# A change to a kernel

A Trainium2 kernel in Tile for eight cores. Each change is traced through the code before it is run; then its result is given, and at the end why.

## The inputs

From the reference program:

~~~python
kernel_name = 'mk_adj_resnorm_d4_adj_r2_e2d566'
~~~

The reference program's inputs, by name, type and shape, before any split over the cores:

~~~text
x: bfloat16 [4096, 128]
adj: bfloat16 [4096, 4096]
L0_gnn_W_in: bfloat16 [128, 128]
L0_gnn_W_out: bfloat16 [128, 128]
L1_gnn_t: bfloat16 [1]
L1_gnn_alpha: bfloat16 [1]
L1_gnn_W: bfloat16 [128, 128]
L1_gnn_b: bfloat16 [128]
L2_gnn_W0: bfloat16 [3, 128, 128]
L2_gnn_b0: bfloat16 [128]
L2_gnn_W1: bfloat16 [3, 128, 128]
L2_gnn_b1: bfloat16 [128]
L3_gnn_beta1: bfloat16 [1]
L3_gnn_beta2: bfloat16 [1]
~~~

## The kernel

This version passes the check below.

~~~python
import heapq
from concourse import mybir
import concourse.bass as bass
from concourse.masks import make_identity
F32 = mybir.dt.float32
BF = mybir.dt.bfloat16
OP = mybir.AluOpType
ACT = mybir.ActivationFunctionType
AX = mybir.AxisListType
NC = 8
N = 4096
R = N // NC
H = 128
NT = R // 128
EPS = 1e-5
SHIFT = 20.0
BETA_MAX = 18.0
PIECE = 0.53
LAND = {2: 1.8, 3: 2.6}
def input_shard_spec():
    return {"adj": (("core_a", "core_b", "hbm"), None)}
def kernel(tc, ins, outs):
    nc = tc.nc
    with tc.sbuf_pool(name="persist", bufs=1) as sb, tc.sbuf_pool(name="work", bufs=4) as wk, \
            tc.psum_pool(name="psum", bufs=1) as ps:
        _body(tc, nc, ins, outs, sb, wk, ps)
class Line:
    def __init__(self):
        self.now, self.n, self.heap, self.free = 0.0, 0, [], {}
    def push(self, gen, at, rank=1, want=None, n=None):
        if n is None:
            self.n += 1
            n = self.n
        heapq.heappush(self.heap, (at, rank, n, gen, want))
    def add(self, gen, after=0.0):
        self.push(gen, self.now + after)
    def run(self):
        while self.heap:
            self.now, rank, n, gen, want = heapq.heappop(self.heap)
            if want:
                free = self.free.get(want[0], 0.0)
                if free > self.now + 1e-6:
                    self.push(gen, free, rank, want, n)
                    continue
                self.free[want[0]] = self.now + want[1]
            try:
                step = next(gen)
            except StopIteration:
                continue
            if isinstance(step, tuple):
                self.push(gen, self.now, step[2], step[:2])
            else:
                self.push(gen, self.now + step)
def on(engine, hop):
    def run(us, issue, wait=True, rank=0):
        yield (engine, us, rank)
        issue()
        if wait:
            yield us + hop
    return run
V, S, T, G = on("V", 0.14), on("S", 0.16), on("T", 0.17), on("G", 0.22)
def _body(tc, nc, ins, outs, sb, wk, ps):
    ps2 = tc.psum_pool(name="psum_small", bufs=1)
    psq = ps2.__enter__()
    adj, x = ins["adj"], ins["x"]
    ve, ac, pe, gp = nc.vector, nc.scalar, nc.tensor, nc.gpsimd
    def acc(name, dt=F32, w=512):
        return ps.tile([128, w], dt, name=name, tag="acc", bufs=4)
    def pq_(name, dt=F32, w=512):
        return psq.tile([128, w], dt, name=name, tag="pq", bufs=3)
    def tp_(name, dt=BF, w=512):
        return psq.tile([128, w], dt, name=name, tag="tp", bufs=1)
    A2 = [sb.tile([128, 2, NT, R], BF, name=f"A{q}") for q in range(NT)]
    A = [A2[c // 2][:, c % 2] for c in range(NC)]
    AT = sb.tile([128, NT, NC, R], BF, name="AT")
    X0 = sb.tile([128, NC, NT, H], BF, name="X0")
    xo = sb.tile([128, NT, H], BF, name="xo")
    ident = sb.tile([128, 128], BF, name="ident")
    make_identity(nc, ident[:])
    for c in range(NC):
        if c == 1:
            pid = nc.sync.partition_id()
            nc.sync.dma_start(out=xo[:], in_=x[bass.ds(pid * R, R), :].rearrange("(p t) f -> p t f", t=NT))
        if c == 0:
            for u in range(0, NT, 2):
                nc.sync.dma_start(out=A[0][:, u:u + 2, :],
                                  in_=adj[:, 0:R].rearrange("(p t) j -> p t j", t=NT)[:, u:u + 2, :])
            continue
        if c == NC - 2:
            nc.sync.dma_start(out=X0[:], in_=x.rearrange("(c p t) f -> p c t f", c=NC, t=NT))
        nc.sync.dma_start(out=A[c],
                          in_=adj[:, c * R:(c + 1) * R].rearrange("(p t) j -> p t j", t=NT))
    def wload(name, ap):
        w = sb.tile([128, H], BF, name=name)
        nc.sync.dma_start(out=w[:], in_=ap)
        return w
    Win = wload("Win", ins["L0_gnn_W_in"][:, :])
    Wout = wload("Wout", ins["L0_gnn_W_out"][:, :])
    W1n = wload("W1n", ins["L1_gnn_W"][:, :])
    sc = sb.tile([128, 3], BF, name="sc")
    for i, nm in enumerate(["L1_gnn_alpha", "L3_gnn_beta1", "L3_gnn_beta2"]):
        nc.sync.dma_start(out=sc[:, i:i + 1], in_=ins[nm][:].unsqueeze(0).to_broadcast([128, 1]))
    b1bc = wload("b1bc", ins["L1_gnn_b"][:].unsqueeze(0).to_broadcast([128, H]))
    Wc = [[wload(f"Wc{l}{k}", ins[f"L2_gnn_W{l}"][k, :, :]) for k in range(3)] for l in range(2)]
    cb = []
    for l in range(2):
        t = sb.tile([128, H], BF, name=f"cb{l}")
        gp.memset(t[:], 0.0)
        nc.sync.dma_start(out=t[0:1, :], in_=ins[f"L2_gnn_b{l}"][:].unsqueeze(0))
        cb.append(t)
    ones = sb.tile([128, 128], BF, name="ones")
    gp.memset(ones[:], 1.0)
    mhalf = sb.tile([128, 2], F32, name="mhalf")
    gp.memset(mhalf[:], -0.5)
    def gbuf(name):
        return [sb.tile([128, NC, 258], BF, name=f"{name}{q}") for q in range(NT)]
    ga, gb_, gc = (gbuf(n) for n in ("ga", "gb", "gc"))
    G1, G2, GT, GH, GT2 = ([g[:, :, 0:H] for g in l] for l in (ga, gb_, gc, ga, gb_))
    GA = [[g[:] for g in l] for l in (gc, ga)]
    FO = [g[:, :, 0:2 * H].rearrange("p c (t f) -> p c t f", t=2) for g in gb_[:2]]
    PA = sb.tile([128, NC, R + 8], BF, name="PA")
    RA = sb.tile([128, NC, R + 8], BF, name="RA")
    nsem = 1 + 4 * 8
    with tc.collective(replica_groups=[list(range(NC))],
                       shared_outs=[g[:] for g in ga + gb_ + gc + [RA]], sems=nsem) as cc:
        semi = iter(cc.sems)
        link = [cc, semi]
        line = Line()
        arrive = {}
        def send(dst, src, key=None):
            if key is not None:
                arrive[key] = line.now + LAND[len(key[0])]
            cc, semi = link
            s = next(semi)
            inc = cc.remote_dma_broadcast_einops(dst, src, remote_sem=s, repeat="R p f -> S p R f")
            cc.wait_inc(s, inc, acquire=[dst])
        rs = sb.tile([128, NT, NC], F32, name="rs")
        with tc.manual_schedule(engines={mybir.EngineType.PE, mybir.EngineType.DVE, mybir.EngineType.Activation}):
            warm = acc("warm")
            for _ in range(16):
                pe.matmul(warm[:, 0:128], lhsT=ident[:], rhs=ident[:], start=True, stop=True)
            yps = {}
            def l0_mm(it, c):
                if it not in yps:
                    yps[it] = acc(f"yp{it}")
                for q in range(NT):
                    pe.matmul(yps[it][:, 0:128], lhsT=X0[:, c, q, :], rhs=AT[:, q, c, it * 128:(it + 1) * 128],
                              start=(q, c) == (0, 0), stop=(q, c) == (NT - 1, NC - 1))
            for c in range(NC):
                if c == NC - 1:
                    for k in range(NC - 1):
                        l0_mm(0, k)
                pts = [(tp_ if t == 3 else pq_)(f"pt{c}_{t}", BF) for t in range(NT)]
                if c == 0:
                    for t in range(NT):
                        for it in range(2):
                            pe.transpose(pts[t][:, it * 128:(it + 1) * 128], A[c][:, it, t:R:NT], ident[:])
                for t in range(NT):
                    pt = pts[t]
                    for it in range(2 if c == 0 else 0, NT):
                        pe.transpose(pt[:, it * 128:(it + 1) * 128], A[c][:, it, t:R:NT], ident[:])
                    csl = PA[:, c, R + 2 * t:R + 2 * t + 2].bitcast(F32)
                    if t % 2:
                        ac.activation(AT[:, t, c, :], pt[:], ACT.Copy, accum_out=csl)
                    else:
                        ve.tensor_scalar(AT[:, t, c, :], pt[:], 1.0, None, op0=OP.mult, op1=OP.add, accum_out=csl)
                pp = acc(f"pp{c}")
                for it in range(NT):
                    pe.matmul(pp[:], lhsT=xo[:, it, :], rhs=A[c][:, it, :], start=it == 0, stop=it == NT - 1)
                ac.activation(PA[:, c, 0:R], pp[:], ACT.Copy)
                for t in range(NT):
                    junk = wk.tile([128, R], BF, name="junk", bufs=2)
                    ve.tensor_scalar(junk[:], A[c][:, t, :], 1.0, None, op0=OP.mult, op1=OP.add,
                                     accum_out=rs[:, t, c:c + 1])
        s = next(semi)
        inc = cc.remote_dma_broadcast_einops(RA[:], PA[:], remote_sem=s, rearrange="R p S f -> S p R f")
        cc.wait_inc(s, inc, acquire=[RA[:]])
        scf = sb.tile([128, 3], F32, name="scf")
        ve.tensor_copy(out=scf[:], in_=sc[:])
        alpha = scf[:, 0:1]
        om_alpha = sb.tile([128, 1], F32, name="om_alpha")
        ve.tensor_scalar(om_alpha[:], alpha, -1.0, 1.0, op0=OP.mult, op1=OP.add)
        deg = sb.tile([128, NT], F32, name="deg")
        ve.tensor_reduce(deg[:], rs[:], axis=AX.X, op=OP.add)
        def guarded_recip(dst, d, cmp, tag):
            z = wk.tile([128, NT], F32, name=f"z{tag}")
            ve.tensor_scalar(z[:], d, 0.0, None, op0=cmp)
            u = wk.tile([128, NT], F32, name=f"u{tag}")
            if cmp == OP.is_le:
                ve.scalar_tensor_tensor(u[:], d, 0.0, z[:], op0=OP.max, op1=OP.add)
            else:
                ve.tensor_tensor(u[:], d, z[:], op=OP.add)
            ve.reciprocal(dst, u[:])
            return z
        rrow = sb.tile([128, NT], F32, name="rrow")
        guarded_recip(rrow[:], deg[:], OP.is_le, "r")
        inv1 = sb.tile([128, NT], F32, name="inv1")
        od = sb.tile([128, NT], F32, name="od")
        ve.tensor_scalar(od[:], deg[:], alpha, om_alpha[:], op0=OP.mult, op1=OP.add)
        z1 = guarded_recip(inv1[:], od[:], OP.is_equal, "o")
        ve.tensor_scalar(z1[:], z1[:], -1.0, 1.0, op0=OP.mult, op1=OP.add)
        ve.tensor_tensor(inv1[:], inv1[:], z1[:], op=OP.mult)
        cdeg = sb.tile([128, NT], F32, name="cdeg")
        ve.tensor_reduce(cdeg[:], RA[:, :, R:R + 8].bitcast(F32).rearrange("p r t -> p t r"), axis=AX.X, op=OP.add)
        rcol = sb.tile([128, NT], F32, name="rcol")
        guarded_recip(rcol[:], cdeg[:], OP.is_le, "c")
        def ln_stats(v, mv):
            st = wk.tile([128, 6], F32, name="st")
            yield from V(0.2, lambda: ve.bn_stats(st[:], v))
            yield from V(0.08, lambda: ve.bn_aggr(mv, st[:]))
        def layernorm(v, dst):
            mv = wk.tile([128, 2], F32, name="mv")
            yield from ln_stats(v, mv[:])
            va = wk.tile([128, 1], F32, name="va")
            yield from V(0.07, lambda: ve.tensor_scalar(va[:], mv[:, 1:2], EPS, None, op0=OP.add))
            rstd = wk.tile([128, 1], F32, name="rstd")
            yield from G(0.51, lambda: gp.tensor_tensor(rstd[:], va[:], mhalf[:, 0:1], op=OP.pow))
            yield from V(0.26, lambda: ve.tensor_scalar(dst, v, mv[:, 0:1], rstd[:], op0=OP.subtract, op1=OP.mult))
        def transposed(dst, src, scale=None):
            p = tp_("tp", BF, 128)[:, 0:128]
            yield from T(0.07, lambda: pe.transpose(p, src, ident[:]))
            kw = {} if scale is None else {"scale": scale}
            yield from S(0.2, lambda: ac.activation(dst, p, ACT.Copy, **kw))
        X1 = sb.tile([128, NT, H], BF, name="X1")
        X1T = sb.tile([128, NT, 128], BF, name="X1T")
        W1T = sb.tile([128, H], BF, name="W1T")
        def l0_main():
            line.add(transposed(W1T[:], W1n[:]))
            for it in range(NT):
                for c in range(NC - 1 if it == 0 else 0, NC):
                    yield from T(PIECE / 2, lambda: l0_mm(it, c), False, 1)
                line.add(l0_tail(it, yps[it]), PIECE / 2 + 0.17)
            yield from main()
        def l0_tail(it, yp):
            yT = wk.tile([128, 128], BF, name="yT")
            yield from S(0.25, lambda: ac.activation(yT[:], yp[:, 0:128], ACT.Copy))
            p1 = pq_("p1")
            yield from T(0.07, lambda: pe.matmul(p1[:, 0:128], lhsT=yT[:], rhs=Win[:], start=True, stop=True))
            v = wk.tile([128, H], F32, name="v0")
            yield from V(0.26, lambda: ve.scalar_tensor_tensor(v[:], p1[:, 0:128], rrow[:, it:it + 1], xo[:, it, :],
                                                               op0=OP.mult, op1=OP.add), False)
            while line.now < 4.0:
                yield 0.1
            p2 = pq_("p2")
            def out_side():
                for r in range(NC):
                    pe.matmul(p2[:, 0:128], lhsT=RA[:, r, it:R:NT], rhs=Wout[:], start=r == 0, stop=r == NC - 1)
            yield from T(0.55, out_side)
            v2 = wk.tile([128, H], F32, name="v2")
            yield from V(0.26, lambda: ve.scalar_tensor_tensor(v2[:], p2[:, 0:128], rcol[:, it:it + 1], v[:],
                                                               op0=OP.mult, op1=OP.add))
            yield from layernorm(v2[:], X1[:, it, :])
            send(G1[it], X1[:, it, :], ("G1", it))
            yield from transposed(X1T[:, it, :], X1[:, it, :], om_alpha[:])
        def prod(G, key, tag, feat_major, emit, pre=None):
            p = [acc(f"{tag}{it}") for it in range(NT)]
            todo = {it: list(range(NT)) for it in range(NT)}
            pq = {}
            while todo:
                pick = [(it, q) for it in todo for q in todo[it] if line.now >= arrive.get((key, q), 1e9)]
                if not pick:
                    yield 0.05
                    continue
                it, q = pick[0]
                first, last = len(todo[it]) == NT, len(todo[it]) == 1
                todo[it].remove(q)
                if last and pre:
                    pq[it] = pq_("pq")[:, 0:128]
                    yield from T(0.14, lambda: pre(it, pq[it]), False, 1)
                def some(cs):
                    for c in cs:
                        a = AT[:, q, c, it * 128:(it + 1) * 128]
                        g = G[q][:, c, :]
                        pe.matmul(p[it][:, 0:128], lhsT=g if feat_major else a, rhs=a if feat_major else g,
                                  start=first and c == 0, stop=last and c == NC - 1)
                for c in range(0, NC, 4):
                    yield from T(PIECE / 2, lambda: some(range(c, c + 4)), False, 1)
                if last:
                    del todo[it]
                    line.add(emit(it, p[it], pq.get(it)), PIECE / 2 + 0.17)
                else:
                    yield PIECE / 2 - 0.1
        X2 = sb.tile([128, NT, H], BF, name="X2")
        X2T = sb.tile([128, NT, 128], BF, name="X2T")
        def pre1(it, pq):
            pe.matmul(pq, lhsT=X1T[:, it, :], rhs=W1T[:], start=True, stop=False)
        def emit1(it, p, pq):
            y = wk.tile([128, 128], BF, name="y1")
            yield from S(0.25, lambda: ac.activation(y[:], p[:, 0:128], ACT.Copy, scale=alpha))
            yield from T(0.07, lambda: pe.matmul(pq, lhsT=y[:], rhs=W1T[:], start=False, stop=True))
            v = wk.tile([128, H], F32, name="v0")
            yield from V(0.26, lambda: ve.scalar_tensor_tensor(v[:], pq, inv1[:, it:it + 1], b1bc[:],
                                                               op0=OP.mult, op1=OP.add))
            v2 = wk.tile([128, H], F32, name="v2")
            yield from V(0.2, lambda: ve.scalar_tensor_tensor(v2[:], v[:], 0.0, X1[:, it, :], op0=OP.max, op1=OP.add))
            yield from layernorm(v2[:], X2[:, it, :])
            send(G2[it], X2[:, it, :], ("G2", it))
            yield from transposed(X2T[:, it, :], X2[:, it, :])
        Hh = sb.tile([128, NT, H], BF, name="Hh")
        HhT = sb.tile([128, NT, 128], BF, name="HhT")
        def cheb(l, Gin, kin, Gt, kt, xT, tail):
            T1 = sb.tile([128, NT, H], BF, name=f"T1_{l}")
            T1T = sb.tile([128, NT, 128], BF, name=f"T1T_{l}")
            def emit_a(it, p, _):
                yield from V(0.26, lambda: ve.tensor_copy(out=T1[:, it, :], in_=p[:, 0:128]))
                send(Gt[it], T1[:, it, :], (kt, it))
                yield from transposed(T1T[:, it, :], T1[:, it, :])
            def pre_b(it, pq):
                pe.matmul(pq, lhsT=ones[:], rhs=cb[l][:], start=True, stop=False)
                pe.matmul(pq, lhsT=xT[:, it, :], rhs=Wc[l][0][:], start=False, stop=False)
                pe.matmul(pq, lhsT=T1T[:, it, :], rhs=Wc[l][1][:], start=False, stop=False)
            def emit_b(it, p, pq):
                t2 = wk.tile([128, 128], BF, name="t2")
                yield from V(0.26, lambda: ve.scalar_tensor_tensor(t2[:], p[:, 0:128], 2.0, xT[:, it, :],
                                                                   op0=OP.mult, op1=OP.subtract))
                yield from T(0.07, lambda: pe.matmul(pq, lhsT=t2[:], rhs=Wc[l][2][:], start=False, stop=True))
                line.add(elu_exp(pq, e := wk.tile([128, H], F32, name="ee")))
                yield from tail(it, pq, e, p)
            def elu_exp(pq, e):
                m = wk.tile([128, H], F32, name="em")
                yield from S(0.25, lambda: ac.activation(m[:], pq, ACT.Relu, scale=-1.0))
                yield from S(0.2, lambda: ac.activation(e[:], m[:], ACT.Exp, scale=-1.0), False)
            yield from prod(Gin, kin, f"ca{l}_", False, emit_a)
            yield from prod(Gt, kt, f"cb{l}_", True, emit_b, pre_b)
        def tail_h(it, pq, e, p):
            r = wk.tile([128, H], F32, name="er")
            yield from V(0.26, lambda: ve.tensor_scalar(r[:], pq, 0.0, -1.0, op0=OP.max, op1=OP.add))
            yield 0.22
            yield from V(0.25, lambda: ve.tensor_tensor(Hh[:, it, :], e[:], r[:], op=OP.add))
            send(GH[it], Hh[:, it, :], ("GH", it))
            yield from transposed(HhT[:, it, :], Hh[:, it, :])
        XN = [sb.tile([128, NT, 258], BF, name=f"XN{l}") for l in range(2)]
        XB = [sb.tile([128, NT, 128], BF, name=f"XB{l}") for l in range(2)]
        epsrow = sb.tile([128, 2], F32, name="epsrow")
        gp.memset(epsrow[:, 0:1], 0.0)
        gp.memset(epsrow[:, 1:2], EPS)
        bh = sb.tile([128, 1], F32, name="bh")
        ve.tensor_scalar(bh[:], scf[:, 1:2], float(H) ** -0.5, None, op0=OP.mult)
        for l in range(2):
            gp.memset(XN[l][:, :, 256:258], 1.0)
        mine = {}
        def attn_send(l, it, xn, bank):
            p = bank[:, 256:320].bitcast(BF)
            yield from T(0.07, lambda: pe.transpose(p, xn, ident[:]))
            if l == 0:
                yield from S(0.2, lambda: ac.activation(XN[l][:, it, 0:128], p, ACT.Copy, scale=float(H) ** -0.5), False)
            else:
                yield from V(0.2, lambda: ve.tensor_copy(out=XN[l][:, it, 0:128], in_=p))
            if l == 0:
                yield from S(0.2, lambda: ac.activation(XB[l][:, it, :], p, ACT.Copy, scale=bh[:]), False)
            else:
                yield from V(0.17, lambda: ve.tensor_scalar(XB[l][:, it, :], XN[l][:, it, 0:128], scf[:, 2:3], None,
                                                            op0=OP.mult), False)
            send(GA[l][it], XN[l][:, it, :], (f"GA{l}", it))
            mine[l, it] = line.now + 0.3
        def tail_x3(it, pq, e, p):
            r = wk.tile([128, H], F32, name="er")
            yield from V(0.26, lambda: ve.scalar_tensor_tensor(r[:], pq, 0.0, X2[:, it, :], op0=OP.max, op1=OP.add))
            v = wk.tile([128, H], F32, name="v2")
            yield 0.22
            yield from V(0.2, lambda: ve.tensor_tensor(v[:], r[:], e[:], op=OP.add))
            mv = wk.tile([128, 2], F32, name="mv")
            yield from ln_stats(v[:], mv[:])
            ab = wk.tile([128, 2], F32, name="ab")
            yield from V(0.07, lambda: ve.scalar_tensor_tensor(ab[:], mv[:, 1:2].to_broadcast([128, 2]),
                                                               1e-24 * EPS / H, epsrow[:], op0=OP.max, op1=OP.add))
            rs2 = wk.tile([128, 2], F32, name="rs2")
            yield from G(0.51, lambda: gp.tensor_tensor(rs2[:, 0:1], ab[:, 0:1], mhalf[:, 0:1], op=OP.pow))
            line.add(x3_norm(it, v, mv, ab, rs2))
            xn = wk.tile([128, H], BF, name="xn")
            yield from V(0.26, lambda: ve.tensor_scalar(xn[:], v[:], mv[:, 0:1], rs2[:, 0:1], op0=OP.subtract,
                                                        op1=OP.mult))
            yield from attn_send(0, it, xn[:], p)
        def x3_norm(it, v, mv, ab, rs2):
            yield from G(0.51, lambda: gp.tensor_tensor(rs2[:, 1:2], ab[:, 1:2], mhalf[:, 0:1], op=OP.pow))
            yield from V(0.26, lambda: ve.tensor_scalar(XN[0][:, it, 128:256], v[:], mv[:, 0:1], rs2[:, 1:2],
                                                        op0=OP.subtract, op1=OP.mult), False)
        def masks():
            for g in range(NC):
                q, c = g // 2, 4 * (g % 2)
                for u in range(0, 4, 2):
                    yield from V(0.35, lambda: ve.tensor_scalar(
                        A[g][:, u:u + 2, :], AT[:, q, c + u:c + u + 2, :], 0.0, 1e-30, op0=OP.is_gt, op1=OP.max),
                        False, 2)
                    yield 1.1
        def main():
            yield from prod(G1, "G1", "a1_", True, emit1, pre1)
            line.add(masks(), 2.0)
            yield from cheb(0, G2, "G2", GT, "T1", X2T, tail_h)
            yield from cheb(1, GH, "GH", GT2, "T2", HhT, tail_x3)
            yield from attn((tail_a, tail_b))
        X4 = sb.tile([128, NT, H], BF, name="X4")
        scores = {}
        def score_bank():
            if not scores:
                ps2.__exit__(None, None, None)
                scores["ctx"] = tc.psum_pool(name="psum_scores", bufs=1, reuse_waits="tile")
                scores["pool"] = scores["ctx"].__enter__()
            return scores["pool"]
        def attn(tails):
            po, Ps, done = {}, {}, {}
            todo = [(l, it, q) for l in range(2) for it in range(NT) for q in range(NT)]
            total, groups = len(todo), []
            count = {}
            def score(l, it, q):
                s_ = score_bank().tile([128, NC, 128], F32, name="s", tag="s", bufs=2)
                for c in range(NC):
                    pe.matmul(s_[:, c, :], lhsT=GA[l][q][:, c, 0:128], rhs=XB[l][:, it, :], start=True, stop=True)
                return s_
            def soft(n, s_):
                l, it, q = groups[n]
                e = wk.tile([128, NC, 128], BF, name="e", bufs=3)
                P = wk.tile([128, NC, 128], BF, name="P", bufs=4)
                parts = 2 if n >= total - 2 else 1
                for u in range(parts):
                    k = slice(NC // parts * u, NC // parts * (u + 1))
                    yield from S(0.905 if parts == 1 else 0.48, lambda: ac.activation(
                        e[:, k, :], s_[:, k, :], ACT.Exp, bias=-SHIFT), False, 1)
                    if u == parts - 1:
                        done[n] = line.now + 0.95 / parts
                    yield 1.05 if parts == 1 else 0.63
                    b = slice(u, u + 1) if parts == 2 else slice(0, 2)
                    four = [t[:].rearrange("p (b k) i -> p b k i", b=2)[:, b] for t in (P, e)]
                    yield from V(0.61 / parts, lambda: ve.tensor_tensor(
                        four[0], four[1], A2[q][:, b, :, 128 * it:128 * (it + 1)], op=OP.min), u == parts - 1)
                Ps[n] = P
            def pv(n):
                l, it, q = groups[n]
                k = count[l, it] = count.get((l, it), 0) + 1
                if k == 1:
                    po[l, it] = acc(f"po{l}_{it}")
                for c in range(NC):
                    pe.matmul(po[l, it][:, 0:129], lhsT=Ps[n][:, c, :], rhs=GA[l][q][:, c, 128:257],
                              start=k == 1 and c == 0, stop=k == NT and c == NC - 1)
            def may_score(l, it, q):
                n = len(groups) - 2
                need = [mine.get((l, it), 1e9), arrive.get((f"GA{l}", q), 1e9), done.get(n, 1e9) if n >= 0 else 0.0]
                return line.now >= max(need)
            nv = 0
            while nv < total:
                n = len(groups)
                ready = [g for g in todo if may_score(*g)] if n - nv < 4 else []
                if ready:
                    todo.remove(ready[0])
                    groups.append(ready[0])
                    yield ("T", PIECE, 1)
                    s_ = score(*ready[0])
                    line.add(soft(n, s_), PIECE + 0.17)
                    yield PIECE
                elif nv in Ps:
                    yield ("T", PIECE, 1)
                    pv(nv)
                    l, it, q = groups[nv]
                    nv += 1
                    yield PIECE
                    if count[l, it] == NT:
                        line.add(tails[l](it, po[l, it]), 0.17)
                else:
                    yield 0.05
        def tail_a(it, p):
            rz = wk.tile([128, 1], F32, name="rz")
            yield from V(0.07, lambda: ve.reciprocal(rz[:], p[:, 128:129]))
            z = wk.tile([128, H], F32, name="ya")
            yield from V(0.2, lambda: ve.tensor_scalar(z[:], p[:, 0:128], rz[:], None, op0=OP.mult))
            y = XN[1][:, it, 128:256]
            yield from V(0.2, lambda: ve.scalar_tensor_tensor(y, z[:], 0.3, z[:], op0=OP.mult, op1=OP.max))
            sq = wk.tile([128, H], F32, name="sq")
            ss = wk.tile([128, 2], F32, name="ss")
            yield from V(0.26, lambda: ve.scalar_tensor_tensor(sq[:], y, 1.0, y, op0=OP.mult, op1=OP.mult,
                                                               accum_out=ss[:, 0:1]))
            yield from V(0.07, lambda: ve.tensor_scalar(ss[:, 1:2], ss[:, 0:1], 1e-24, None, op0=OP.max))
            rn = wk.tile([128, 1], F32, name="rn")
            yield from G(0.51, lambda: gp.tensor_tensor(rn[:], ss[:, 1:2], mhalf[:, 0:1], op=OP.pow))
            xn = wk.tile([128, H], BF, name="xn")
            yield from V(0.17, lambda: ve.tensor_scalar(xn[:], y, rn[:], None, op0=OP.mult))
            yield from attn_send(1, it, xn[:], p)
        def tail_b(it, p):
            rz = wk.tile([128, 1], F32, name="rz")
            yield from V(0.07, lambda: ve.reciprocal(rz[:], p[:, 128:129]), False)
            y = wk.tile([128, H], F32, name="ya")
            z = wk.tile([128, H], F32, name="yz")
            yield from S(0.25, lambda: ac.activation(z[:], p[:, 0:128], ACT.Relu, scale=0.7))
            yield from V(0.26, lambda: ve.scalar_tensor_tensor(y[:], p[:, 0:128], 0.3, z[:], op0=OP.mult, op1=OP.add))
            v2 = wk.tile([128, H], F32, name="v2")
            yield from V(0.2, lambda: ve.scalar_tensor_tensor(v2[:], y[:], rz[:], XN[0][:, it, 128:256],
                                                              op0=OP.mult, op1=OP.add))
            yield from layernorm(v2[:], X4[:, it, :])
            h, u = divmod(it, 2)
            send(FO[h][:, :, u, :], X4[:, it, :])
            if u == 1:
                nc.sync.dma_start(
                    out=outs[0].rearrange("(c p t) f -> p c t f", c=NC, t=NT)[:, :, 2 * h:2 * h + 2, :], in_=FO[h])
        E = mybir.EngineType
        with tc.manual_schedule(engines={E.PE, E.DVE, E.Activation, E.Pool}):
            line.add(l0_main())
            line.run()
        pss, ps3 = scores["pool"], scores["ctx"]
        big = sb.tile([1, 2], F32, name="big")
        ve.tensor_scalar(big[:], scf[0:1, 1:3], -1.0, None, op0=OP.mult)
        ve.tensor_tensor(big[:], big[:], scf[0:1, 1:3], op=OP.max)
        ve.tensor_tensor(big[:, 0:1], big[:, 0:1], big[:, 1:2], op=OP.max)
        flag = sb.tile([1, 1], mybir.dt.int32, name="flag")
        ve.tensor_scalar(flag[:], big[:, 0:1], BETA_MAX, None, op0=OP.is_gt)
    def row_max_attn(l, tail):
        S = AT[:, 0:2].rearrange("p q c i -> p (q c i)").bitcast(F32)
        P = X0[:].rearrange("p c t f -> p (c t f)")
        for it in range(NT):
            for g in range(NC):
                q, c = g // 2, 4 * (g % 2)
                s_ = acc("rs")
                pe.matmul(s_[:], lhsT=XN[l][:, it, 0:128], rhs=GA[l][q][:, c:c + 4, 0:128], start=True, stop=True)
                mt = pss.tile([128, 4, 128], BF, name="mt", tag="s", bufs=2)
                for k in range(4):
                    pe.transpose(mt[:, k, :], A[g][:, k, it * 128:(it + 1) * 128], ident[:])
                sg = S[:, g * R:(g + 1) * R]
                m = wk.tile([128, R], F32, name="P", bufs=4)
                ve.tensor_scalar(m[:], mt[:].rearrange("p k i -> p (k i)"), 0.5, None, op0=OP.is_gt)
                ve.scalar_tensor_tensor(sg, s_[:], scf[:, 1 + l:2 + l], m[:], op0=OP.mult, op1=OP.mult)
                ve.tensor_scalar(m[:], m[:], 1e9, -1e9, op0=OP.mult, op1=OP.add)
                ve.tensor_tensor(sg, sg, m[:], op=OP.add)
            nmx = wk.tile([128, 1], F32, name="ss")
            ve.tensor_reduce(nmx[:], S, axis=AX.X, op=OP.max)
            ve.tensor_scalar(nmx[:], nmx[:], -1.0, None, op0=OP.mult)
            ac.activation(P, S, ACT.Exp, bias=nmx[:])
            po = acc("rpo")
            for g in range(NC):
                q, c = g // 2, 4 * (g % 2)
                pt = pss.tile([128, R], BF, name="rpt", tag="s", bufs=2)
                for k in range(4):
                    j = g * R + k * 128
                    pe.transpose(pt[:, k * 128:(k + 1) * 128], P[:, j:j + 128], ident[:])
                ve.tensor_copy(out=PA[:, g, 0:R], in_=pt[:])
                for k in range(4):
                    pe.matmul(po[:, 0:129], lhsT=PA[:, g, k * 128:(k + 1) * 128], rhs=GA[l][q][:, c + k, 128:257],
                              start=g == 0 and k == 0, stop=g == 7 and k == 3)
            for _ in tail(it, po):
                pass
    redo = nc.values_load(flag[0:1, 0:1], min_val=0, max_val=1)
    with tc.If(redo > 0):
        with tc.collective(replica_groups=[list(range(NC))], shared_outs=[g[:] for g in ga + gb_[:2]], sems=8) as cc2:
            link[:] = [cc2, iter(cc2.sems)]
            row_max_attn(0, tail_a)
            row_max_attn(1, tail_b)
    ps3.__exit__(None, None, None)
~~~

## The check

Each version is built for the chip and then run in the instruction-level simulator with its race detector on. The run must end, and the outputs must be finite and agree with the reference within bounds. A version can fail by a data race, a semaphore race, a deadlock, NaN or inf, wrong values, a read of memory that it has not written, or a refusal by the build. The simulator fills memory that was never written with NaN and refuses most reads of bytes that still belong to an earlier tile. Tile gives a tile its slot at its first write; tiles of one tag take their slots in the order in which the code first writes them, while other ready work may be reordered; a deadlock over slots is found when the kernel is built.

## Change 1, to the kernel above

~~~diff
--- before.py
+++ after.py
@@ -16,7 +16,7 @@
 SHIFT = 20.0
 BETA_MAX = 18.0
 PIECE = 0.53
-LAND = {2: 1.8, 3: 2.6}
+LAND = 1.8
 def input_shard_spec():
     return {"adj": (("core_a", "core_b", "hbm"), None)}
 def kernel(tc, ins, outs):
@@ -120,7 +120,7 @@
     FO = [g[:, :, 0:2 * H].rearrange("p c (t f) -> p c t f", t=2) for g in gb_[:2]]
     PA = sb.tile([128, NC, R + 8], BF, name="PA")
     RA = sb.tile([128, NC, R + 8], BF, name="RA")
-    nsem = 1 + 4 * 8
+    nsem = 1 + 4 * 10
     with tc.collective(replica_groups=[list(range(NC))],
                        shared_outs=[g[:] for g in ga + gb_ + gc + [RA]], sems=nsem) as cc:
         semi = iter(cc.sems)
@@ -129,7 +129,7 @@
         arrive = {}
         def send(dst, src, key=None):
             if key is not None:
-                arrive[key] = line.now + LAND[len(key[0])]
+                arrive[key] = line.now + LAND
             cc, semi = link
             s = next(semi)
             inc = cc.remote_dma_broadcast_einops(dst, src, remote_sem=s, repeat="R p f -> S p R f")
@@ -351,7 +351,7 @@
             else:
                 yield from V(0.17, lambda: ve.tensor_scalar(XB[l][:, it, :], XN[l][:, it, 0:128], scf[:, 2:3], None,
                                                             op0=OP.mult), False)
-            send(GA[l][it], XN[l][:, it, :], (f"GA{l}", it))
+            send(GA[l][it][:, :, 0:128], XN[l][:, it, 0:128], (f"GA{l}", it))
             mine[l, it] = line.now + 0.3
         def tail_x3(it, pq, e, p):
             r = wk.tile([128, H], F32, name="er")
@@ -374,7 +374,8 @@
         def x3_norm(it, v, mv, ab, rs2):
             yield from G(0.51, lambda: gp.tensor_tensor(rs2[:, 1:2], ab[:, 1:2], mhalf[:, 0:1], op=OP.pow))
             yield from V(0.26, lambda: ve.tensor_scalar(XN[0][:, it, 128:256], v[:], mv[:, 0:1], rs2[:, 1:2],
-                                                        op0=OP.subtract, op1=OP.mult), False)
+                                                        op0=OP.subtract, op1=OP.mult))
+            send(GA[0][it][:, :, 128:258], XN[0][:, it, 128:258], ("GV0", it))
         def masks():
             for g in range(NC):
                 q, c = g // 2, 4 * (g % 2)
@@ -402,9 +403,8 @@
             todo = [(l, it, q) for l in range(2) for it in range(NT) for q in range(NT)]
             total, groups = len(todo), []
             count = {}
-            def score(l, it, q):
-                s_ = score_bank().tile([128, NC, 128], F32, name="s", tag="s", bufs=2)
-                for c in range(NC):
+            def score(s_, cs, l, it, q):
+                for c in cs:
                     pe.matmul(s_[:, c, :], lhsT=GA[l][q][:, c, 0:128], rhs=XB[l][:, it, :], start=True, stop=True)
                 return s_
             def soft(n, s_):
@@ -424,12 +424,12 @@
                     yield from V(0.61 / parts, lambda: ve.tensor_tensor(
                         four[0], four[1], A2[q][:, b, :, 128 * it:128 * (it + 1)], op=OP.min), u == parts - 1)
                 Ps[n] = P
-            def pv(n):
+            def pv(n, cs):
                 l, it, q = groups[n]
-                k = count[l, it] = count.get((l, it), 0) + 1
-                if k == 1:
+                k = count[l, it] = count.get((l, it), 0) + (0 in cs)
+                if k == 1 and 0 in cs:
                     po[l, it] = acc(f"po{l}_{it}")
-                for c in range(NC):
+                for c in cs:
                     pe.matmul(po[l, it][:, 0:129], lhsT=Ps[n][:, c, :], rhs=GA[l][q][:, c, 128:257],
                               start=k == 1 and c == 0, stop=k == NT and c == NC - 1)
             def may_score(l, it, q):
@@ -443,18 +443,17 @@
                 if ready:
                     todo.remove(ready[0])
                     groups.append(ready[0])
-                    yield ("T", PIECE, 1)
-                    s_ = score(*ready[0])
-                    line.add(soft(n, s_), PIECE + 0.17)
-                    yield PIECE
+                    s_ = score_bank().tile([128, NC, 128], F32, name="s", tag="s", bufs=2)
+                    for c in range(0, NC, 4):
+                        yield from T(PIECE / 2, lambda: score(s_, range(c, c + 4), *ready[0]), False, 1)
+                    line.add(soft(n, s_), PIECE / 2 + 0.17)
                 elif nv in Ps:
-                    yield ("T", PIECE, 1)
-                    pv(nv)
+                    for c in range(0, NC, 4):
+                        yield from T(PIECE / 2, lambda: pv(nv, range(c, c + 4)), False, 1)
                     l, it, q = groups[nv]
                     nv += 1
-                    yield PIECE
                     if count[l, it] == NT:
-                        line.add(tails[l](it, po[l, it]), 0.17)
+                        line.add(tails[l](it, po[l, it]), PIECE / 2 + 0.17)
                 else:
                     yield 0.05
         def tail_a(it, p):
@@ -467,7 +466,9 @@
             sq = wk.tile([128, H], F32, name="sq")
             ss = wk.tile([128, 2], F32, name="ss")
             yield from V(0.26, lambda: ve.scalar_tensor_tensor(sq[:], y, 1.0, y, op0=OP.mult, op1=OP.mult,
-                                                               accum_out=ss[:, 0:1]))
+                                                               accum_out=ss[:, 0:1]), False)
+            send(GA[1][it][:, :, 128:258], XN[1][:, it, 128:258], ("GV1", it))
+            yield 0.4
             yield from V(0.07, lambda: ve.tensor_scalar(ss[:, 1:2], ss[:, 0:1], 1e-24, None, op0=OP.max))
             rn = wk.tile([128, 1], F32, name="rn")
             yield from G(0.51, lambda: gp.tensor_tensor(rn[:], ss[:, 1:2], mhalf[:, 0:1], op=OP.pow))
@@ -537,7 +538,7 @@
                 pass
     redo = nc.values_load(flag[0:1, 0:1], min_val=0, max_val=1)
     with tc.If(redo > 0):
-        with tc.collective(replica_groups=[list(range(NC))], shared_outs=[g[:] for g in ga + gb_[:2]], sems=8) as cc2:
+        with tc.collective(replica_groups=[list(range(NC))], shared_outs=[g[:] for g in ga + gb_[:2]], sems=12) as cc2:
             link[:] = [cc2, iter(cc2.sems)]
             row_max_attn(0, tail_a)
             row_max_attn(1, tail_b)
~~~

### Trace

1. The diff, hunk by hunk.
 - `LAND` becomes the scalar 1.8; `GA0` and `GA1` used 2.6.
 - `nsem` goes from 33 to 41.
 - `send` adds the scalar.
 - `attn_send` sends only columns 0:128 of `XN[l]` into columns 0:128 of `GA[l][it]`.
 - `x3_norm` gains a hop and sends columns 128:258 into `GA[0][it]`, key `GV0`.
 - `score` and `pv` take a range of `c`; the tile `s` is made by the caller, before the T grant.
 - The attention loop issues halves through `T(PIECE / 2, ...)`.
 - `tail_a` sends columns 128:258 into `GA[1][it]`, then yields 0.4.
 - `cc2` takes 12 semaphores.

2. Do the semaphores suffice? In the main collective one goes to `RA`, then four each go to G1, G2, T1, GH, T2, GA0, GA1 and FO: 1+32 = 33, the old constant. GV0 and GV1 add 8, giving 41 = `1 + 4 * 10`. In the redo, `tail_a` sends GV1 and GA1 for four rows (8) and `tail_b` sends four FO pieces: 12. `x3_norm` does not run there. Both iterators end exactly, and within its collective every send keeps its own semaphore, so there no wait can be met by another send's increments.

3. Are the shapes of the split legal? `GA[l][it]` is `[128, 8, 258]`. The slices are `[128, 8, 128]` from `[128, 128]` and `[128, 8, 130]` from `[128, 130]`, matching "R p f -> S p R f". The G1 sends already use a 128-column slice of a 258-column row. The second slice starts 256 bytes into a 516-byte row, aligned for BF. `shared_outs` names all of `ga` and `gc`.

4. Who writes each byte now read? Scores read `GA[l][q][:, c, 0:128]`, which the first send fills. `pv` reads 128:257, filled by GV0 or GV1. In `XN[l]`, columns 256:258 come from `gp.memset(XN[l][:, :, 256:258], 1.0)`, 128:256 from `x3_norm` or from `y` in `tail_a`, both issued before their sends, and 0:128 from `attn_send` before its send. No byte is missing.

5. Could a `pv` be traced before the GV0 acquire of its `q`? `may_score` tests `GA0` and never `GV0`, so the line clock decides. Let `x3_norm` be added at t. The Pool pow gives about t+0.73 and the V write with its hop t+1.13, then the send. On the other path `xn` (0.40), the transpose (0.24) and the two S copies put the GA0 send near t+0.9. A score on that `q` starts no sooner than about t+2.7; `soft` then takes about 0.7+1.05+0.75 before `Ps[n]` exists, so `pv` comes after t+5. Pool backlog from neighbouring rows, two pows of 0.51 each, adds perhaps 1.5. GV0 stays well ahead. GV1 is sent before the pow that precedes the GA1 send, so it is earlier still.

6. Do the new remote writes hit bytes that another core still reads? `gc[:, :, 0:128]` held GT. A core sends GA0 after consuming all T2 pieces; a peer's T2 piece comes from its `prod(GH)`, issued on PE after its GT product. The Trainium skill states that matmuls start and complete in program order, so those reads are over. Columns 128:258 of `gc` and `ga` have no earlier user in the main pass: the G1, GH and GT views stop at column 128, and FO lies in `gb_`. GV1 needs a finished `pv` row, hence every core's GA0 and GV0. In the redo, GV1 goes to a range which the old GA1 send also wrote.

7. Does the shorter `LAND` close `ps2` while `pq` tiles are still in use? `score_bank()` exits the pool at the first ready score, now before the T grant. The `s` tiles take 2 × 2 banks, exactly the four of `pq` and `tp`. The last users of `pq` are in row 3 of the second Chebyshev product: `emit_b`, then `r` in `tail_x3` and the `Relu` of `elu_exp`, within about 1.5 of its emit if uncontended.

8. The clock for that question. Row 0's tail costs t2 0.40, matmul 0.24, r 0.40, the 0.22 yield, add 0.34, statistics 0.56, ab 0.21, pow 0.73, xn 0.40, transpose 0.24 and copies near 0.4: about 4.2 uncontended. The send then adds 1.8, so the pool closes some 6.0 or more after row 0's emit. Row 3's emit follows row 0's by the finishing pattern of `prod`. If the T2 pieces arrive far apart, rows finish 0.53 apart and row 3 is only 1.6 later. If they are all available at the start, rows finish 2.26 apart and row 3 is 6.8 later, past the close.

9. Which pattern holds? If G1 pieces are taken to leave about 2.1 apart, row finishes in the first product are bunched, and the V work of `emit1` (about 1.07 a row) spreads G2. Running the pick rule on that gives T1 offsets near 0, 0.53, 2.7, 4.8; then GH offsets near 0, 0.5, 1.1, 3.2; then T2 again near 0, 0.53, 2.7, 4.8. The last product then runs (0,0),(0,1),(1,0),(1,1),(2,0),(0,2),(1,2),(2,1),(2,2),(0,3): row 0 ends near 5.3 and row 3 near 8.5, 3.2 apart. The last `pq` use falls by about 3.2+1.5 = 4.7 after row 0's emit, against a close at 6.0 or later. The margin is a little over 1, and V contention from neighbouring tails lengthens row 0's chain. The hand count favours safety, without certainty.

10. Are the halves of `score` and `pv` right? Group 0: c 0..3 fill the first bank of `s`, 4..7 the second, each matmul with `start=True` over its own columns, so cleared bits lose no sum. In `pv`, the first half has `0 in cs`, so count goes 0→1 and `po` is made; the second half adds False and keeps k = 1, with `start` false. A middle trip gives k = 2 for both halves. The last gives k = 4, `stop` at c = 7. `count == NT` is tested after both halves. The lambdas run before `c` or `nv` changes. Other PE work between halves goes to other banks.

11. Could the added sends deadlock? Each send's source write and each pow are traced before the dependent step, and every core runs the same order with the trigger before its wait. No cycle appears. `yield 0.4` changes only the clock; the true dependence on `ss` is tracked.

12. Forecast: the split, counts and flags agree. The riskiest change is the earlier close of `ps2`; the order of `prod` together with row 0's long tail chain keeps it after row 3's last `pq` read by about a microsecond of the line clock. A pass is expected, with an access to a closed tile as the residual danger.

Verdict before the run: it passes the check (chance of passing: 75 in 100).

### Result

The version deadlocked.

~~~text
concourse.bass_interp.DeadlockException: Deadlock detected!
Core 0, ins I-1808, BassTilePoolBoundary (release boundary of pool psum_small) from kernel.py::397 deadlocked waiting for instruction I-1836, InstTensorScalarPtr from kernel.py::358 to complete in instruction I-1808
Core 0, ins I-1808, BassTilePoolBoundary (release boundary of pool psum_small) from kernel.py::397 deadlocked waiting for instruction I-1850, InstActivation from kernel.py::321 to complete in instruction I-1808
Core 0, ins I-1808, BassTilePoolBoundary (release boundary of pool psum_small) from kernel.py::397 deadlocked waiting for instruction I-1826, InstMatmult from kernel.py::316 to complete in instruction I-1808
Core 0, ins I-1808, BassTilePoolBoundary (release boundary of pool psum_small) from kernel.py::397 deadlocked waiting for instruction I-4635, BassTileRelease from test.py::544 to start in instruction I-1808
Core 0, ins I-1809, BassTilePoolBoundary (alloc boundary of pool psum_scores) from kernel.py::399 deadlocked waiting for instruction I-1808, BassTilePoolBoundary (release boundary of pool psum_small) from kernel.py::397 to start in instruction I-1809
Core 0, ins I-1813, InstMatmult from kernel.py::408 deadlocked waiting for instruction I-1809, BassTilePoolBoundary (alloc boundary of pool psum_scores) from kernel.py::399 to complete in instruction I-1813
Core 0, ins I-1814, InstMatmult from kernel.py::408 deadlocked waiting for instruction I-1809, BassTilePoolBoundary (alloc boundary of pool psum_scores) from kernel.py::399 to complete in instruction I-1814
Core 0, ins I-1814, InstMatmult from kernel.py::408 deadlocked waiting for instruction I-1813, InstMatmult from kernel.py::408 to start in instruction I-1814
Core 0, ins I-1815, InstMatm
~~~

## Trying a fix

Steps 7 to 9 raise this danger, but their clock estimate clears it wrongly. I-1808, the release of `psum_small` at line 397, waits for later-numbered `pq` users: I-1826 (316, the last matmul of `emit_b`), I-1836 (358, `r` in `tail_x3`) and I-1850 (321, the `Relu` of `elu_exp`). I-1813 and I-1814 (408) are scores waiting for the new pool's boundary I-1809. The engines follow traced order, so I-1826 stands behind those scores on PE, and I-1808 needs I-1826: a cycle. The message is cut after I-1814. `LAND = 1.8` set it off: the first `GA0` score becomes ready 0.8 earlier, before the last rows have used `pq`. The close must follow both `pq` readers of all four rows. A count tested in `may_score` supplies that order whatever the clock, while restoring 2.6 would leave another guess. `emit_b`'s matmul precedes both readers.

~~~diff
--- before.py
+++ after.py
@@ -321,4 +321,5 @@
                 yield from S(0.25, lambda: ac.activation(m[:], pq, ACT.Relu, scale=-1.0))
                 yield from S(0.2, lambda: ac.activation(e[:], m[:], ACT.Exp, scale=-1.0), False)
+                drained.append(l)
             yield from prod(Gin, kin, f"ca{l}_", False, emit_a)
             yield from prod(Gt, kt, f"cb{l}_", True, emit_b, pre_b)
@@ -340,4 +341,5 @@
             gp.memset(XN[l][:, :, 256:258], 1.0)
         mine = {}
+        drained = []
         def attn_send(l, it, xn, bank):
             p = bank[:, 256:320].bitcast(BF)
@@ -357,4 +359,5 @@
             r = wk.tile([128, H], F32, name="er")
             yield from V(0.26, lambda: ve.scalar_tensor_tensor(r[:], pq, 0.0, X2[:, it, :], op0=OP.max, op1=OP.add))
+            drained.append(1)
             v = wk.tile([128, H], F32, name="v2")
             yield 0.22
@@ -436,5 +439,5 @@
                 n = len(groups) - 2
                 need = [mine.get((l, it), 1e9), arrive.get((f"GA{l}", q), 1e9), done.get(n, 1e9) if n >= 0 else 0.0]
-                return line.now >= max(need)
+                return drained.count(1) == 2 * NT and line.now >= max(need)
             nv = 0
             while nv < total:
~~~

Each row of the second Chebyshev layer adds two marks, one after `Exp` and one after `r`, so eight marks mean that every `pq` access is already traced when `score_bank` closes the pool. `Exp` is then also traced before any `soft` can occupy the scalar line. The count is reached without any score, so the loop cannot stall on it. PSUM totals are unchanged. What remains is a fault of the split sends that the deadlock hid; that looks unlikely. Chance of passing: 84 in 100.

The patched version passed the check.

The run confirms that eight marks in `may_score` cure the deadlock for the check; the patched version was not run on a chip. The split sends and `LAND = 1.8` stay. The "must" in "The close must follow both `pq` readers of all four rows" is too strong: a reader may be traced after the close if neither it nor what it waits for stands behind an instruction that needs the new pool. The count is a simple sufficient order. A mark after `Exp`, not a `pq` reader, and one a hop after `r` ask a little more still. `pv` still tests no `GV0` arrival and leaves that order to the line clock.

## Why change 1 failed

The rule comes from the code and the message: under `manual_schedule` PE, DVE, Activation and Pool keep the issue order, so no access to the old pool's tiles, nor anything it waits for, may stand on its engine behind an instruction that needs the new pool. Issuing every such access before the first instruction that needs the new pool is enough. Before the change only the line clock gave that order, through the 2.6 of the three-letter key `GA0`. The tile call ahead of the T grant also moved the close a little earlier.

On a chip. The build stops while the instructions are being ordered, so no program exists and nothing reaches a chip.

The trace in hindsight. Step 9 went wrong: "The hand count favours safety, without certainty", and step 12 built the pass on it. Steps 7 and 8 had found the right place, the shortened `LAND` and the exit in `score_bank()`, and a spacing, 6.8, at which the order would fail. Step 9 then took emit times from rough arrival offsets, which left about 1 of margin, and counted contention only where it lengthens row 0's chain and not where it delays row 3's own `pq` readers. Step 8's 0.53 and step 9's 3.2 also leave out the 0.14 of `T(0.14, lambda: pre(it, pq[it]), False, 1)` once a row, which the 2.26 counts: with it rows finish 0.67 apart, and the 3.2 becomes about 3.6. Step 8's "copies near 0.4" is too long as well: both copies pass `False`, so the send follows the first by 0.2, and the uncontended close falls near 5.7, not 6.0.

The margin was trusted although nothing in `may_score` mentioned the `pq` readers: its needs were `mine`, `arrive` and `done`. That absence showed an unguarded close, which the patched version guards with a count. The passing kernel's own margin was small: an arrival 0.8 earlier, with the tile call ahead of the grant, was enough to put the close before I-1826, so there the first score came after that matmul by less than 0.8 plus the wait for the grant.

Step 7 left the failure's form vague, and step 12 named an access to a closed tile; with issue order fixed the result is a cycle. Step 11's "No cycle appears" looked only at sends and omitted the pool boundary. The semaphore counts of step 2, 41 and 12, stand.

To carry over. When a change alters a constant of the line clock, check whether a pool's close hangs on that clock alone; under a fixed issue order no instruction on the old pool's tiles, nor anything it waits for, may stand behind one that needs the new pool, and issuing all of the old pool's users first ensures this.
